# A change to a kernel

A Trainium2 kernel in raw Bass. Each change is traced through the code before it is run; then its result is given, and at the end why.

## The inputs

From the reference program:

~~~python
kernel_name = 'mk_audio_tower_d1_tok_audfeat256_r4_620835'
~~~

The reference program's inputs, by name, type and shape:

~~~text
x: float32 [128, 64, 750]
L0_tok_w: float32 [1, 64]
L0_tok_b: float32 [1]
L0_attn_Q: float32 [8, 32, 64]
L0_attn_K: float32 [8, 32, 64]
L0_attn_VO: float32 [8, 64, 64]
L0_ffn_hl_w: float32 [4, 16, 64]
L0_ffn_hl_b: float32 [4, 16]
L0_ffn_wq: float32 [4, 4, 16, 16]
L0_ffn_wk: float32 [4, 16, 16]
L0_ffn_wv: float32 [4, 16, 16]
L0_ffn_gate_w: float32 [4, 4, 64]
L0_ffn_gate_b: float32 [4, 4]
L0_ffn_ln_g: float32 [16]
L0_ffn_ln_b: float32 [16]
L0_ffn_fc1_w: float32 [16, 16]
L0_ffn_fc1_b: float32 [16]
L0_ffn_fc2_w: float32 [16, 16]
L0_ffn_fc2_b: float32 [16]
L0_ffn_fnorm_g: float32 [16]
L0_ffn_fnorm_b: float32 [16]
L0_ffn_fgate_w: float32 [4, 64]
~~~

## The kernel

This version passes the check below. Parts that the changes do not touch are left out, as marked.

~~~python
from contextlib import ExitStack
import concourse.bass as bass
from concourse import mybir
F32 = mybir.dt.float32
BF16 = mybir.dt.bfloat16
ALU = mybir.AluOpType
ACT = mybir.ActivationFunctionType
AX = mybir.AxisListType
NBATCH, NFEAT, NTIME = 128, 64, 750
KW = 8
NTOK = -(-NTIME // KW)
TP = 96
HEADS, RANK = 8, 32
NH, NE, HD = 4, 4, 16
QB = 32
WIDTH = [QB, 2 * QB, NTOK]
# ... lines 17 to 21 left out
def positive(v):
    return not isinstance(v, int) or v > 0
def exists(m, total):
    return not isinstance(m, int) or 0 <= m < total
def bcast(ap, axis, n):
    ap = ap.unsqueeze(axis)
    shape = list(ap.shape)
    shape[axis] = n
    return ap.broadcast_to(shape)
def audio_tower(nc, x, tok_w, tok_b, attn_q, attn_k, attn_vo, hl_w, hl_b, wq, wk, wv, gate_w, gate_b,
                ln_g, ln_b, fc1_w, fc1_b, fc2_w, fc2_b, fnorm_g, fnorm_b, fgate_w, out):
    with ExitStack() as ctx:
        def sb(name, shape, dt=F32):
            return ctx.enter_context(nc.sbuf_tensor(name, shape, dt))
        def sem(name):
            return ctx.enter_context(nc.semaphore(name))
        psum = ctx.enter_context(nc.psum_tensor("psum", [128, 8, 512], F32))
        ident_w = sb("ident_w", [128, 130])
        ident = ident_w[:, 0:128]
        neg_half = sb("neg_half", [TP, 16])
# ... lines 42 to 48 stand in the diff
        zeroed2 = sem("zeroed2")
        zeroed3 = sem("zeroed3")
        zeroed4 = sem("zeroed4")
        pool_own = sem("pool_own")
        consts_ready = sem("consts_ready")
        tok_loaded = sem("tok_loaded")
# ... lines 55 to 69 stand in the diff
        tok_maxed = sem("tok_maxed")
        tok_shifted = sem("tok_shifted")
# ... lines 72 to 79 left out
        h_pooled = sem("h_pooled")
        x_pairs = x.rearrange("(p two) f t -> p (two f) t", two=2)
# ... lines 82 to 104 stand in the diff
        ln_rstd = sem("ln_rstd")
        ln_done = sem("ln_done")
        at_turned = sem("at_turned")
        at_xT = sem("at_xT")
        at_projected = sem("at_projected")
        at_q = sem("at_q")
        at_scored = sem("at_scored")
        at_maxed = sem("at_maxed")
        at_shifted = sem("at_shifted")
        at_exped = sem("at_exped")
        at_summed = sem("at_summed")
        at_inverted = sem("at_inverted")
        at_normed = sem("at_normed")
        at_pturned = sem("at_pturned")
        at_pT = sem("at_pT")
        at_mixed = sem("at_mixed")
        at_cT = sem("at_cT")
        at_out = sem("at_out")
        at_added = sem("at_added")
# ... lines 124 to 138 stand in the diff
        wk_s = sb("wk_s", [HD, NH, HD])
        wvT = sb("wvT", [HD, NH, HD])
        m_s = sb("m_s", [HD, NH, NE, HD])
        aq = sb("aq", [NFEAT + 1, NE, NH, 32])
        wsx = sb("wsx", [NFEAT + 1, NH, 32])
        wtok = sb("wtok", [NFEAT + 1, 2, NH, HD])
# ... lines 145 to 149 left out
        b1 = sb("b1", [NFEAT, 1])
# ... lines 151 to 161 left out
        q3 = sb("q3", [128, 2, 4, NJ, NE, QB])
        va = sb("va", [TP, 2, 4, NH, 32])
        nz = sb("nz", [TP, 2, 4, NH, HD])
        resid = sb("resid", [TP, NH, HD])
# ... lines 166 to 175 stand in the diff
        gs = sb("gs", [TP, 2, 16])
        gr = sb("gr", [TP, 2, 16])
        yy = sb("yy", [TP, 2, 256])
        st = sb("st", [TP, 2, 2, 4, 16])
# ... lines 180 to 186 stand in the diff
        fo = sb("fo", [TP, 2, 256])
# ... lines 188 to 190 left out
        fm = sb("fm", [TP, 2, 4])
# ... lines 192 to 197 stand in the diff
            y_made y_sum y_cent y_sq y_var y_eps y_rstd y_mul y_gam fx_made r1_fxt r1_fxc r1_fc1 r1_hx h_masked r1_fc2 t_made z_made
            z_sum z_cent z_sq z_var z_eps z_rstd z_mul z_gam fo_made r1_fot r1_foc r1_fl fl_maxed fl_shifted fl_exped
            fl_summed fl_inv fl_w fo_mul ho_made causal_set"""
        S = {n: sem(n) for n in names3.split()}
# ... lines 202 to 208 left out
        F_ = psum[:, 0, :]
        def front_bank(g, e):
            return psum[:, (e + 1) % 4 if isinstance(g, int) and g == 0 else 0, 0:4 * TP]
        SJ = [psum[:, 2, NH * WIDTH[1]:NH * (WIDTH[1] + WIDTH[0])].rearrange("p (n u) -> p n u", n=NH),
              psum[:, 2, 0:NH * WIDTH[1]].rearrange("p (n u) -> p n u", n=NH),
              psum[:, 1, 0:NH * WIDTH[2]].rearrange("p (n u) -> p n u", n=NH)]
        CT = psum[:, 5, 0:NE * TP]
# ... lines 216 to 222 left out
        def _(sp):
# ... lines 224 to 267 left out
            for g2 in range(2):
                sp.wait_ge(out_done[g2], 16 * NQUAD // 2)
        @block.gpsimd
        def _(pool):
            pool.memset(ident_w[:, :], 0.0).then_inc(zeroed, 1)
            pool.memset(neg_half[:, :], -0.5).then_inc(zeroed, 1)
            pool.memset(xs[:, :, NTIME:NTOK * KW], 0.0).then_inc(zeroed, 1)
# ... lines 275 to 278 left out
            pool.affine_select(out=ident, in_=ident, compare_op=ALU.not_equal, fill=1.0,
# ... lines 280 to 286 stand in the diff
                pool.wait_ge(x_weighted_a, p + 1)
                pool.tensor_tensor(w[:, 0:4, :], w[:, 0:4, :], w[:, 4:8, :], ALU.add).then_inc(x_fold, 1)
            def tokens(q):
                for v in range(V1):
                    fold(q, v)
            tokens(0)
            with pool.Fori(1, NPAIR // V1) as q:
                tokens(q)
            def ln_power(g):
                pool.wait_ge(ln_var, g + 1)
# ... lines 297 to 315 stand in the diff
            cA = causA[:, :].rearrange("p (e t) -> p e t", e=NE)
            pool.affine_select(out=cA, in_=cA, compare_op=ALU.not_equal, fill=1.0, base=0,
                               pattern=[[0, NE], [-1, QB]], channel_multiplier=1).then_inc(causal_set, 1)
# ... lines 319 to 327 stand in the diff
            def guard(m, v, g):
                pool.wait_ge(c_normed, m + 1)
                pool.wait_ge(f_va, g + 1)
                o = o3[:, v // 4, v % 4, :, :, :]
                pool.tensor_tensor(o, o, bcast(nz[:, v // 4, v % 4, :, :], 2, NE), ALU.mult).then_inc(c_guarded, 1)
            def gates(g, g2):
                pool.wait_ge(g_inv, g + 1)
                e = ge[:, g2, :].rearrange("p (a e) -> p a e", e=NE)
                pool.tensor_tensor(e, e, bcast(gr[:, g2, :], 2, NE), ALU.mult).then_inc(g_gs, 1)
                pool.wait_ge(g_gs, g + 1)
                o = o3[:, g2, :, :, :, :].rearrange("p b n e d -> p (b n e) d")
                pool.tensor_tensor(o, o, bcast(ge[:, g2, :], 2, HD), ALU.mult).then_inc(g_mul, 1)
            def norm_square(g, g2, k, cent, sq):
                pool.wait_ge(cent, g + 1)
                pool.tensor_tensor(ysq[:, g2, k, :], yc[:, g2, k, :], yc[:, g2, k, :], ALU.mult).then_inc(sq, 1)
# ... lines 343 to 367 left out
            def experts(q):
                for v in range(V2):
# ... lines 370 to 396 left out
                    if v % 4 == 3 and exists(g + 2, NQUAD):
# ... lines 398 to 407 stand in the diff
            experts(3)
            with pool.Fori(4, NBATCH // V2 - 1) as q:
# ... lines 410 to 413 left out
        def _(pe):
            def turn(q, v):
# ... lines 416 to 420 left out
                for k in range(KW):
                    mm = pe.matmul(turned(v % 2)[:, k, 0:130], xs[:, v, k:NTOK * KW:KW], ident_w[:, :],
                                   start=True, stop=True)
                mm.then_inc(x_turned, 1)
# ... lines 425 to 430 left out
            with pe.Fori(1, NPAIR // V1) as q:
                tokens(q)
# ... lines 433 to 442 stand in the diff
                for e in range(NE):
                    c = HD * (NE * n + e)
                    mm = pe.matmul(psum[0:HD, 1, c:c + HD], wq_s[:, n, e, :], wk_s[:, n, :], start=True, stop=True)
            mm.then_inc(w_made, 1)
            pe.wait_ge(w_read, 1)
            for n in range(NH):
                pe.matmul(psum[0:NFEAT + 1, 1, 64 * n:64 * n + 64], whl[:, n, :], m_s[:, n, :, :].rearrange("p e d -> p (e d)"),
                          start=True, stop=True)
                pe.matmul(psum[0:NFEAT + 1, 2, HD * n:HD * n + HD], whl[:, n, :], wvT[:, n, :], start=True, stop=True)
                mm = pe.matmul(psum[0:NFEAT + 1, 2, 64 + HD * n:64 + HD * n + HD], whl[:, n, :], ident[0:HD, 0:HD],
                               start=True, stop=True)
# ... lines 454 to 538 stand in the diff
                    pe.wait_ge(f_qc, 4 * g)
                pe.wait_ge(ln3_done, g + 1)
                pe.transpose(F_[:, 0:TP], xn3[:, 0:2, :].rearrange("p b f -> p (b f)"), ident[0:TP, 0:TP])
                for b in range(1, 4):
                    mm = pe.transpose(F_[0:NFEAT, TP * b:TP * b + TP], xn3[:, b, :], ident[0:TP, 0:TP])
                mm.then_inc(f_turned, 1)
# ... lines 545 to 548 left out
            def front_tok(g, g2):
# ... lines 550 to 553 left out
                mm.then_inc(f_tok, 1)
# ... lines 555 to 640 left out
            def experts(q):
                for v in range(V2):
# ... lines 643 to 692 left out
                    if v % 4 == 1 and more:
                        front_tok(g + 1, f2)
                    rest(19)
                    if v % 4 == 2 and more:
                        front_q(g + 1, f2, 1)
                    if v % 4 == 3 and more:
# ... lines 699 to 714 stand in the diff
            experts(3)
            with pe.Fori(4, NBATCH // V2 - 1) as q:
# ... lines 717 to 720 left out
        def _(act):
# ... lines 722 to 725 left out
            def weigh(q, v):
# ... lines 727 to 735 left out
                ins.then_inc(x_weighted_a, 1)
            def store_h(q, v):
# ... lines 738 to 740 left out
                for b in range(2):
                    ins = act.activation(h[0:NTOK, bass.ds(2 * V1 * q + (2 * v + b), 1), :].rearrange("p o f -> p (o f)"),
                                         x_sum[0:NTOK, v, NFEAT * b:NFEAT * (b + 1)], ACT.Copy,
                                         scale=tok_r[0:NTOK, v, b:b + 1])
                ins.then_inc(h_pooled, 1)
            def tokens(q):
                for v in range(V1):
                    exp_tok(q, v)
                    weigh(q, v)
                    if exists(V1 * q + v - 2, NPAIR):
                        store_h(q if v > 1 else q - 1, (v - 2) % V1)
            tokens(0)
# ... lines 753 to 759 stand in the diff
            act.wait_ge(w_made, 2)
            act.activation(aq[:, :, :, 0:HD].rearrange("p e n d -> p n e d"),
                           psum[0:NFEAT + 1, 1, 0:256].rearrange("p (n e d) -> p n e d", n=NH, e=NE), ACT.Copy).then_inc(w_read, 1)
            act.activation(wtok[:, :, :, :].rearrange("p a n d -> p (a n d)"), psum[0:NFEAT + 1, 2, 0:128], ACT.Copy).then_inc(w_read, 1)
# ... lines 764 to 820 stand in the diff
            def front_diag(g, g2):
                act.wait_ge(f_sx, g + 1)
                for n in range(NH):
                    rows = slice(32 * n, 32 * n + 32)
                    ins = act.activation(sxd[rows, g2, :, n, :], F_[rows, 0:4 * TP].rearrange("p (b t) -> p b t", b=4)[:, :, 0:NTOK],
                                         ACT.Copy)
                ins.then_inc(f_diag, 1)
            def front_q(g, g2, e):
                act.wait_ge(f_q, 4 * g + e + 1)
                act.activation(q3[:, g2, :, :, e, :], front_bank(g, e).rearrange("p (b j t) -> p b j t", b=4, j=NJ),
                               ACT.Copy).then_inc(f_qc, 1)
            def exp3(m, v):
# ... lines 833 to 836 left out
                ins.then_inc(s_exped, 1)
# ... lines 838 to 846 left out
            def experts(q):
                for v in range(V2):
# ... lines 849 to 887 left out
                    if v % 4 == 1 and exists(G13, NQUAD):
                        g2 = (v - 13) // 4 % 2
                        act.wait_ge(r1_fc1, G13 + 1)
                        act.activation(hx[:, g2, :], R1[0:NFEAT, 0:4 * TP], ACT.Relu, bias=b1[:, :]).then_inc(r1_hx, 1)
# ... lines 892 to 897 left out
                    if v % 4 == 2 and more:
                        front_q(g + 1, f2, 1)
                    if v % 4 == 3 and more:
                        front_q(g + 1, f2, 3)
# ... lines 902 to 910 stand in the diff
            experts(0)
# ... lines 912 to 914 left out
            with act.Fori(4, NBATCH // V2 - 1) as q:
# ... lines 916 to 919 left out
        def _(dve):
            def shift_tok(q, v):
                p, v2 = V1 * q + v, v % 2
                dve.wait_ge(x_turned, p + 1)
                s = tok_s[0:NTOK, v2, :].rearrange("p (k b) -> p k b", b=2)
                dve.tensor_scalar(s, turned(v2)[:, :, 128:130], tokb[0:NTOK, :], None, ALU.add).then_inc(tok_scored, 1)
# ... lines 926 to 930 left out
            def weigh(q, v):
# ... lines 932 to 938 left out
                dve.tensor_tensor(xw[0:NTOK, v2, 0:KD, :].rearrange("p k (b f) -> p k b f", b=2),
                                  turned(v2)[:, 0:KD, 0:128].rearrange("p k (b f) -> p k b f", b=2),
                                  bcast(e.rearrange("p (k b) -> p k b", b=2)[:, 0:KD, :], 3, NFEAT), ALU.mult).then_inc(x_weighted, 1)
# ... lines 942 to 944 left out
                dve.reciprocal(tok_r[0:NTOK, v, :], tok_l[0:NTOK, v2, :]).then_inc(tok_inverted, 1)
            def sum_tok(q, v):
                p, v2 = V1 * q + v, v % 2
                dve.wait_ge(x_fold, p + 1)
                dve.tensor_reduce(x_sum[0:NTOK, v, :], xw[0:NTOK, v2, 0:4, :].rearrange("p k c -> p c k"), AX.X,
                                  ALU.add).then_inc(x_summed, 1)
            def tokens(q):
                for v in range(V1):
                    shift_tok(q, v)
# ... lines 954 to 962 stand in the diff
            dve.memset(aq[:, :, :, :], 0.0).then_inc(zeroed3, 1)
# ... lines 964 to 966 left out
            dve.memset(va[:, :, :, :, HD:32], 1.0).then_inc(zeroed4, 1)
# ... lines 968 to 970 left out
            tokens(0)
# ... lines 972 to 978 stand in the diff
                        ins = dve.bn_stats(ln_bn[:, b, :], h[:, bass.ds(4 * g + b, 1), :].rearrange("p o f -> p (o f)"))
# ... lines 980 to 1045 stand in the diff
                    ins = dve.bn_stats(l3_bn[:, b, :], h[:, bass.ds(4 * g + b, 1), :].rearrange("p o f -> p (o f)"))
                ins.then_inc(ln3_stat, 1)
                dve.wait_ge(ln3_stat, g + 1)
                dve.memset(spot[:, :], 0.0)
                for b in range(4):
                    ins = dve.bn_aggr(l3_mv[:, b, :], l3_bn[:, b, :])
                ins.then_inc(ln3_agg, 1)
                dve.wait_ge(ln3_agg, g + 1)
                dve.tensor_scalar(l3_ve[:, 0:4], l3_mv[:, 0:4, 1], EPS_LN, None, ALU.add).then_inc(ln3_var, 1)
# ... lines 1055 to 1156 left out
            def experts(q):
                for v in range(V2):
# ... lines 1159 to 1200 left out
                        norm3(m - 2, (v - 2) % V2, 2 * q + (v - 2) // 4)
                    if v % 4 == 3 and exists(g + 2, NQUAD):
# ... lines 1203 to 1215 stand in the diff
            experts(2)
            experts(3)
            with dve.Fori(4, NBATCH // V2 - 1) as q:
# ... lines 1219 to 1239 left out
~~~

## The check

Each version is built for the chip and then run in the instruction-level simulator with its race detector on. The run must end, and the outputs must be finite and agree with the reference within bounds. A version can fail by a data race, a semaphore race, a deadlock, NaN or inf, wrong values, a read of memory that it has not written, or a refusal by the build. The simulator fills memory that was never written with NaN and refuses most reads of bytes that still belong to an earlier tile.

## Change 1, to the kernel above

~~~diff
--- before.py
+++ after.py
@@ -42,7 +42,7 @@
         tokb = sb("tokb", [TP, 1])
         q_w = sb("q_w", [RANK, HEADS, NFEAT])
         k_w = sb("k_w", [RANK, HEADS, NFEAT])
-        g_w = sb("g_w", [128, HEADS * NFEAT])
+        g_w = sb("g_w", [128, 2, 128])
         vo_w = sb("vo_w", [128, HEADS // 2, NFEAT])
         h = sb("h", [TP, NBATCH, NFEAT])
         zeroed = sem("zeroed")
@@ -55,15 +55,12 @@
         attn_loaded = sem("attn_loaded")
         NPAIR = NBATCH // 2
         V1 = 4
-        xs = sb("xs", [128, V1, NTOK * KW])
         tok_s = sb("tok_s", [TP, 2, 2 * KW])
         tok_m = sb("tok_m", [TP, 2, 2])
         tok_d = sb("tok_d", [TP, 2, 2 * KW])
         tok_e = sb("tok_e", [TP, 2, 2 * KW])
         tok_l = sb("tok_l", [TP, 2, 2])
         tok_r = sb("tok_r", [TP, V1, 2])
-        xw = sb("xw", [TP, 2, KW, 128])
-        x_sum = sb("x_sum", [TP, V1, 128])
         x_loaded = [sem(f"x_loaded{i}") for i in range(V1)]
         x_turned = sem("x_turned")
         tok_scored = sem("tok_scored")
@@ -82,23 +79,27 @@
         def turned(v2):
             return psum[0:NTOK, 4 * v2:4 * v2 + 4, :].rearrange("p a (two c) -> p (a two) c", two=2)
         V2 = 8
+        V4 = 4
         NQUAD = NBATCH // 4
         HP = HEADS // 2
         NT = 3
+        TB = 32
         ln_bn = sb("ln_bn", [TP, 4, 6])
         ln_mv = sb("ln_mv", [TP, 4, 2])
         ln_ve = sb("ln_ve", [TP, 4])
         ln_rs = sb("ln_rs", [TP, 4])
         spot = sb("spot", [1, 1])
-        xn = sb("xn", [TP, 2, 4, 2, NFEAT])
-        xT = sb("xT", [128, 2, 4, 2, NTOK])
-        qs = sb("qs", [128, 2, 4, HP, TP])
-        mx = sb("mx", [128, 2, NT, 2])
-        pl = sb("pl", [128, 2, NT, 2])
-        pr = sb("pr", [128, 4, NT, 2])
-        pu = sb("pu", [128, 4, NT, 2, NTOK])
-        pT = sb("pT", [NTOK, 2, HP * TP])
-        cT = sb("cT", [128, 2, HP, TP])
+        xc = sb("xc", [TP, 4, NFEAT])
+        xn = sb("xn", [TP, V4, 4, 2, NFEAT])
+        xT = sb("xT", [128, 2, 4, TP])
+        kp = sb("kp", [128, 2, 4, HP, TP])
+        mx = sb("mx", [128, NT, 2, HP])
+        pl = sb("pl", [128, NT, 2, HP])
+        pr = sb("pr", [128, NT, 2, HP])
+        pu = sb("pu", [128, NT, 2, HP, NTOK])
+        pT = sb("pT", [NTOK, 2, 2, HP, NT, 4, TB])
+        cT = sb("cT", [128, 4, HP, TP])
+        ln_cent = sem("ln_cent")
         ln_stat = sem("ln_stat")
         ln_agg = sem("ln_agg")
         ln_var = sem("ln_var")
@@ -124,15 +125,18 @@
         g_made = sem("g_made")
         g_ready = sem("g_ready")
         at_Q = psum[:, 0, 0:4 * TP].rearrange("p (b t) -> p b t", b=4)
-        def at_S(v):
-            s = psum[:, 1 + 2 * (v % 2):3 + 2 * (v % 2), :].rearrange("p a (two c) -> p (a two) c", two=2)
-            return s[:, 0:NT, 0:2 * NTOK]
-        def at_proj(g, hp):
-            bank = hp if isinstance(g, int) and g == 0 else 0
-            return psum[:, bank, 0:4 * TP].rearrange("p (b t) -> p b t", b=4)[:, :, 0:NTOK]
-        at_P = psum[0:NTOK, 5, 0:NT * 128]
-        at_C = psum[:, 6, 0:HP * TP]
-        at_O = psum[0:TP, 7, 0:NFEAT]
+        def at_proj(half):
+            return psum[:, 7 * half, 0:4 * TP].rearrange("p (b t) -> p b t", b=4)
+        def at_bank(slot, par):
+            return psum[:, 1 + 2 * slot + par, 0:HP * NTOK]
+        def at_S(slot):
+            return psum[:, 1 + 2 * slot:3 + 2 * slot, 0:HP * NTOK].rearrange("p a (h u) -> p a h u", h=HP)
+        def at_P(ring):
+            return psum[0:NTOK, 5 + ring, :]
+        def at_C(ring):
+            return psum[:, 5 + ring, 0:HP * TP]
+        def at_O(half):
+            return psum[0:TP, 6, 0:2 * NFEAT]
         NJ = 3
         whl = sb("whl", [HD, NH, NFEAT + 1])
         wq_s = sb("wq_s", [HD, NH, NE, HD])
@@ -166,10 +170,7 @@
         mx3 = sb("mx3", [128, 2, NJ, NH])
         pu3 = sb("pu3", [128, 2, NH, NJ, NTOK])
         ct3 = sb("ct3", [128, NE, TP])
-        pT3 = sb("pT3", [NTOK, NH, NE, NJ, QB])
         r3 = sb("r3", [TP, 2, NH * NE])
-        o3 = sb("o3", [TP, 2, 4, NH, NE, HD])
-        oT = sb("oT", [128, 2, 4, TP])
         gl = sb("gl", [TP, 2, 64])
         ge = sb("ge", [TP, 2, 64])
         gm = sb("gm", [TP, 2, 16])
@@ -180,7 +181,6 @@
         yc = sb("yc", [TP, 2, 2, 256])
         ysq = sb("ysq", [TP, 2, 2, 256])
         fx = sb("fx", [TP, 2, 256])
-        fxT = sb("fxT", [NFEAT, 2, 4 * TP])
         hx = sb("hx", [NFEAT, 2, 4 * TP])
         hxm = sb("hxm", [NFEAT + 1, 2, 4 * TP])
         ft = sb("ft", [TP, 2, 256])
@@ -192,6 +192,14 @@
         fs = sb("fs", [TP, 2, 4])
         fr = sb("fr", [TP, 2, 4])
         ho = sb("ho", [TP, 2, 256])
+        with ExitStack() as early:
+            xs = early.enter_context(nc.sbuf_tensor("xs", [128, V1, NTOK * KW], F32))
+            xw = early.enter_context(nc.sbuf_tensor("xw", [TP, 2, KW, 128], F32))
+            x_sum = early.enter_context(nc.sbuf_tensor("x_sum", [TP, V1, 128], F32))
+        pT3 = sb("pT3", [NTOK, NH, NE, NJ, QB])
+        o3 = sb("o3", [TP, 2, 4, NH, NE, HD])
+        oT = sb("oT", [128, 2, 4, TP])
+        fxT = sb("fxT", [NFEAT, 2, 4 * TP])
         names3 = """ff_loaded w_made w_read ln3_stat ln3_agg ln3_var ln3_rstd ln3_done f_turned f_xT f_sx f_diag
             f_tok f_va f_q f_qc f_resid s_scored s_maxed s_shifted s_exped p_turned p_copied p_mixed c_copied c_turned c_inv c_normed
             c_guarded r0_turned r0_copied r0_gated g_added g_maxed g_shifted g_exped g_summed g_inv g_gs g_mul g_sum
@@ -280,7 +288,7 @@
                                base=0, pattern=[[-1, 128]], channel_multiplier=1).then_inc(pool_own, 1)
             pool.wait_ge(pool_own, 1)
             pool.memset(h[64:TP, :, :], 0.0).then_inc(zeroed2, 1)
-            pool.wait_ge(zeroed2, 4)
+            pool.wait_ge(zeroed2, 1)
             def fold(q, v):
                 p, w = V1 * q + v, xw[0:NTOK, v % 2, :, :]
                 pool.wait_ge(x_weighted, p + 1)
@@ -297,19 +305,36 @@
                 if positive(g):
                     pool.wait_ge(ln_done, g)
                 pool.tensor_tensor(ln_rs[:, 0:4], ln_ve[:, 0:4], neg_half[:, 0:4], ALU.pow).then_inc(ln_rstd, 1)
-            def norm_p(m, v):
-                pool.wait_ge(at_inverted, m + 1)
-                p = pu[:, v % 4, :, :, :].rearrange("p a b u -> p (a b) u")
-                pool.tensor_tensor(p, p, bcast(pr[:, v % 4, :, :].rearrange("p a b -> p (a b)"), 2, NTOK),
+            def ln_apply(g, r):
+                pool.wait_ge(ln_agg, g + 1)
+                pool.tensor_tensor(xc[:, :, :], h[:, bass.ds(4 * g, 4), :], bcast(ln_mv[:, :, 0], 2, NFEAT),
+                                   ALU.subtract).then_inc(ln_cent, 1)
+                pool.wait_ge(ln_cent, g + 1)
+                pool.wait_ge(ln_rstd, g + 1)
+                if positive(4 * (g - V4)):
+                    pool.wait_ge(at_mixed, 4 * (g - V4) + 4)
+                elif not isinstance(g, int) or g == V4:
+                    pool.wait_ge(at_mixed, 4)
+                for a in range(2):
+                    ins = pool.tensor_tensor(xn[:, r, :, a, :], xc[:, :, :], bcast(ln_rs[:, :], 2, NFEAT), ALU.mult)
+                ins.then_inc(ln_done, 1)
+            def norm_p(s, j):
+                pool.wait_ge(at_inverted, s + 1)
+                p = pu[:, j, :, :, :].rearrange("p a b u -> p (a b) u")
+                pool.tensor_tensor(p, p, bcast(pr[:, j, :, :].rearrange("p a b -> p (a b)"), 2, NTOK),
                                    ALU.mult).then_inc(at_normed, 1)
-            def attention(q):
-                for v in range(V2):
-                    m, g = V2 * q + v, 2 * q + v // 4
-                    if exists(m - 1, NBATCH):
-                        norm_p(m - 1, (v - 1) % V2)
-                    if v % 4 == 0 and exists(g + 1, NQUAD):
-                        ln_power(g + 1)
-            ln_power(0)
+            def attention(g, r):
+                for j in range(NT):
+                    s = NT * g + j
+                    if exists(s - 1, NT * NQUAD):
+                        norm_p(s - 1, (j - 1) % NT)
+                    if j == 1 and exists(g + 2, NQUAD):
+                        ln_power(g + 2)
+                    if j == 2 and exists(g + 2, NQUAD):
+                        ln_apply(g + 2, (r + 2) % V4)
+            for g in range(2):
+                ln_power(g)
+                ln_apply(g, g)
             pool.memset(causA[:, :], 0.0).then_inc(causal_set, 1)
             pool.memset(causB[:, :, :], 0.0).then_inc(causal_set, 1)
             pool.wait_ge(causal_set, 2)
@@ -319,9 +344,11 @@
             pool.affine_select(out=causB[:, :, :], in_=causB[:, :, :], compare_op=ALU.is_ge, fill=MASKED, base=0,
                                pattern=[[0, NH], [-1, QB]], channel_multiplier=1).then_inc(causal_set, 1)
             pool.wait_ge(causal_set, 4)
-            attention(0)
-            with pool.Fori(1, NBATCH // V2 - 1) as q:
-                attention(q)
+            for r in range(V4):
+                attention(r, r)
+            with pool.Fori(1, NQUAD // V4 - 1) as q:
+                for r in range(V4):
+                    attention(V4 * q + r, r)
             def power3(g):
                 pool.wait_ge(ln3_var, g + 1)
                 pool.tensor_tensor(l3_rs[:, 0:4], l3_ve[:, 0:4], neg_half[:, 0:4], ALU.pow).then_inc(ln3_rstd, 1)
@@ -398,10 +425,13 @@
                         power3(g + 2)
                     for s in (12, 18, 21, 8, 11, 17):
                         rest(s)
+            for r in range(V4 - 1):
+                attention(NQUAD - V4 + r, r)
             power3(0)
             power3(1)
-            attention(NBATCH // V2 - 1)
-            attention(NBATCH // V2)
+            attention(NQUAD - 1, V4 - 1)
+            attention(NQUAD, 0)
+            attention(NQUAD + 1, 1)
             experts(0)
             experts(1)
             experts(2)
@@ -433,10 +463,13 @@
             pe.wait_ge(x_weighted, NPAIR - 1)
             pe.wait_ge(x_weighted_a, NPAIR - 1)
             pe.wait_ge(attn_loaded, 16 * 4)
-            pe.wait_ge(zeroed2, 4)
-            for hd in range(HEADS):
-                mm = pe.matmul(psum[0:NFEAT, 0, NFEAT * hd:NFEAT * (hd + 1)], q_w[:, hd, :], k_w[:, hd, :],
-                               start=True, stop=True)
+            pe.wait_ge(zeroed2, 1)
+            for half in range(2):
+                for i in range(2):
+                    for par in range(2):
+                        hd = 2 * (2 * i + half) + par
+                        mm = pe.matmul(psum[64 * half:64 * half + 64, 0, 64 * (2 * i + par):64 * (2 * i + par) + 64],
+                                       k_w[:, hd, :], q_w[:, hd, :], start=True, stop=True)
             mm.then_inc(g_made, 1)
             pe.wait_ge(ff_loaded, FF_LOADS)
             for n in range(NH):
@@ -454,85 +487,125 @@
             mm.then_inc(w_made, 1)
             pe.wait_ge(w_read, 4)
             pe.wait_ge(g_ready, 1)
-            def turn_x(g, g2):
+            def turn_x(g, r):
                 pe.wait_ge(ln_done, g + 1)
                 if positive(4 * g):
                     pe.wait_ge(at_q, 4 * g)
                 for b in range(4):
-                    mm = pe.transpose(at_Q[:, b, :], xn[:, g2, b, :, :].rearrange("p a f -> p (a f)"), ident[0:TP, 0:TP])
+                    mm = pe.transpose(at_Q[:, b, :], xn[:, r, b, :, :].rearrange("p a f -> p (a f)"), ident[0:TP, 0:TP])
                 mm.then_inc(at_turned, 1)
-            def project(g, g2, hp):
-                if hp == 0:
+            def project(g, r, i):
+                if i == 0:
                     pe.wait_ge(at_xT, g + 1)
-                elif positive(g):
-                    pe.wait_ge(at_q, 4 * g + hp)
-                pe.matmul(at_proj(g, hp), g_w[:, 128 * hp:128 * (hp + 1)], xT[:, g2, :, 0, :],
-                          start=True, stop=True).then_inc(at_projected, 1)
-            def score(m, g, v):
-                b, g2 = v % 4, v // 4
+                else:
+                    pe.wait_ge(at_q, 4 * g + 2)
+                for half in range(2):
+                    rows = slice(64 * half, 64 * half + 64)
+                    mm = pe.matmul(at_proj(half), g_w[rows, i, :], xT[rows, r % 2, :, :], start=True, stop=True)
+                mm.then_inc(at_projected, 1)
+            def score_room(g, j):
+                s = NT * g + j
+                if j == 0:
+                    pe.wait_ge(at_q, 4 * g + 4)
+                if positive(s - 1):
+                    pe.wait_ge(at_shifted, s - 1)
+            def score(g, r, j):
+                for b in range(4):
+                    for par in range(2):
+                        rows = slice(64 * par, 64 * par + 64)
+                        mm = pe.matmul(at_bank((r + j) % 2, par)[TB * b:TB * b + TB, :],
+                                       xT[rows, r % 2, b, TB * j:TB * j + TB], kp[rows, r % 2, b, :, 0:NTOK],
+                                       start=True, stop=True)
+                mm.then_inc(at_scored, 1)
+            def turn_p(s, j, par, ring):
+                pe.wait_ge(at_normed, s + 1)
+                if positive(2 * s + par - 1):
+                    pe.wait_ge(at_pT, 2 * s + par - 1)
+                for hp in range(HP):
+                    mm = pe.transpose(at_P(ring)[:, 128 * hp:128 * hp + 128], pu[:, j, par, hp, :], ident)
+                mm.then_inc(at_pturned, 1)
+            def mix(g, r, b, ring):
                 if b == 0:
-                    pe.wait_ge(at_q, 4 * g + 4)
-                if positive(m - 1):
-                    pe.wait_ge(at_shifted, m - 1)
-                q = qs[:, g2, b, :, :].rearrange("p a t -> p (a t)")
-                for t in range(NT):
-                    mm = pe.matmul(at_S(v)[:, t, :], q[:, 128 * t:128 * (t + 1)],
-                                   xT[:, g2, b, :, :].rearrange("p a u -> p (a u)"), start=True, stop=True)
-                mm.then_inc(at_scored, 1)
-            def turn_p(m, v, par):
-                pe.wait_ge(at_normed, m + 1)
-                if positive(2 * m + par):
-                    pe.wait_ge(at_pT, 2 * m + par)
-                for t in range(NT):
-                    mm = pe.transpose(at_P[:, 128 * t:128 * (t + 1)], pu[:, v % 4, t, par, :], ident)
-                mm.then_inc(at_pturned, 1)
-            def mix(m, v, par):
-                pe.wait_ge(at_pT, 2 * m + par + 1)
-                if par == 0 and positive(m):
-                    pe.wait_ge(at_cT, m)
-                pe.matmul(at_C[64 * par:64 * par + 64, :], xn[0:NTOK, v // 4, v % 4, 0, :], pT[:, par, :],
-                          start=True, stop=True).then_inc(at_mixed, 1)
-            def give_out(m, v):
-                pe.wait_ge(at_cT, m + 1)
-                if positive(m):
-                    pe.wait_ge(at_added, m)
-                for hp in range(HP):
-                    mm = pe.matmul(at_O, cT[:, v % 2, hp, :], vo_w[:, hp, :], start=(hp == 0), stop=(hp == HP - 1))
+                    pe.wait_ge(at_pT, 2 * NT * g + 2 * NT)
+                elif b == 1 and exists(g + 1, NQUAD):
+                    pe.wait_ge(at_pT, 2 * NT * g + 2 * NT + 1)
+                elif b == 2:
+                    pe.wait_ge(at_cT, 4 * g + 2)
+                elif b == 3:
+                    pe.wait_ge(at_cT, 4 * g + 1)
+                    if exists(g + 1, NQUAD):
+                        pe.wait_ge(at_pT, 2 * NT * g + 2 * NT + 2)
+                for par in range(2):
+                    mm = pe.matmul(at_C(ring)[64 * par:64 * par + 64, :], xn[0:NTOK, r, b, 0, :],
+                                   pT[:, r % 2, par, :, :, b, :], start=True, stop=True)
+                mm.then_inc(at_mixed, 1)
+            def give_out(g, half):
+                pe.wait_ge(at_cT, 4 * g + 4)
+                if half == 1:
+                    pe.wait_ge(at_added, 2 * g + 1)
+                for b in (2 * half, 2 * half + 1):
+                    for hp in range(HP):
+                        mm = pe.matmul(at_O(half)[:, NFEAT * (b % 2):NFEAT * (b % 2) + NFEAT], cT[:, b, hp, :], vo_w[:, hp, :],
+                                       start=(hp == 0), stop=(hp == HP - 1))
                 mm.then_inc(at_out, 1)
-            def attention(q):
-                for v in range(V2):
-                    m, g, g2 = V2 * q + v, 2 * q + v // 4, (v // 4 + 1) % 2
-                    more = exists(g + 1, NQUAD)
-                    v2, v3 = (v - 2) % V2, (v - 3) % V2
-                    if exists(m - 2, NBATCH):
-                        turn_p(m - 2, v2, 0)
-                    if v % 4 == 3 and more:
-                        project(g + 1, g2, 1)
-                    if exists(m, NBATCH):
-                        score(m, g, v)
-                    if exists(m - 2, NBATCH):
-                        turn_p(m - 2, v2, 1)
-                    if v % 4 == 2 and more:
-                        turn_x(g + 1, g2)
-                    if v % 4 == 3 and more:
-                        project(g + 1, g2, 2)
-                    if exists(m - 3, NBATCH):
-                        give_out(m - 3, v3)
-                    if v % 4 == 2 and more:
-                        project(g + 1, g2, 0)
-                    if v % 4 == 3 and more:
-                        project(g + 1, g2, 3)
-                    if exists(m - 2, NBATCH):
-                        mix(m - 2, v2, 0)
-                        mix(m - 2, v2, 1)
+            def attention(g, r):
+                more, now, before, past = (exists(g + d, NQUAD) for d in (1, 0, -1, -2))
+                s, r1, b1 = NT * g, (r + 1) % V4, (r - 1) % V4
+                if now:
+                    score_room(g, 0)
+                if more:
+                    turn_x(g + 1, r1)
+                if now:
+                    score(g, r, 0)
+                if before:
+                    turn_p(s - 2, 1, 0, 0)
+                if past:
+                    give_out(g - 2, 0)
+                if before:
+                    if past:
+                        pe.wait_ge(at_cT, 4 * (g - 2) + 4)
+                    turn_p(s - 2, 1, 1, 0)
+                if now:
+                    score_room(g, 1)
+                if more:
+                    project(g + 1, r1, 0)
+                if now:
+                    score(g, r, 1)
+                if past:
+                    give_out(g - 2, 1)
+                if before:
+                    turn_p(s - 1, 2, 0, 0)
+                if more:
+                    project(g + 1, r1, 1)
+                if now:
+                    score_room(g, 2)
+                if before:
+                    if past:
+                        pe.wait_ge(at_added, 2 * (g - 2) + 2)
+                    turn_p(s - 1, 2, 1, 1)
+                if now:
+                    score(g, r, 2)
+                    turn_p(s, 0, 0, 0)
+                if before:
+                    mix(g - 1, b1, 0, 1)
+                    mix(g - 1, b1, 1, 0)
+                if now:
+                    if before:
+                        pe.wait_ge(at_cT, 4 * (g - 1) + 1)
+                    turn_p(s, 0, 1, 1)
+                if before:
+                    mix(g - 1, b1, 2, 0)
+                    mix(g - 1, b1, 3, 1)
             turn_x(0, 0)
-            for hp in range(HP):
-                project(0, 0, hp)
+            for i in range(2):
+                project(0, 0, i)
             pe.wait_ge(x_weighted, NPAIR)
             pe.wait_ge(x_weighted_a, NPAIR)
-            attention(0)
-            with pe.Fori(1, NBATCH // V2 - 1) as q:
-                attention(q)
+            for r in range(V4):
+                attention(r, r)
+            with pe.Fori(1, NQUAD // V4 - 1) as q:
+                for r in range(V4):
+                    attention(V4 * q + r, r)
             pe.wait_ge(causal_set, 4)
             def front_turn(g, g2):
                 if positive(g):
@@ -699,16 +772,18 @@
                         front_q(g + 1, f2, 3)
                     if exists(m - 1, NBATCH):
                         mix3(m - 1, (v - 1) % V2)
-            attention(NBATCH // V2 - 1)
+            for r in range(V4):
+                attention(NQUAD - V4 + r, r)
             pe.wait_ge(at_q, HP * NQUAD)
             front_turn(0, 0)
-            attention(NBATCH // V2)
+            attention(NQUAD, 0)
             front_sx(0, 0)
+            attention(NQUAD + 1, 1)
             front_tok(0, 0)
-            pe.wait_ge(at_shifted, NBATCH)
+            pe.wait_ge(at_shifted, NT * NQUAD)
             for e in range(NE):
                 front_q(0, 0, e)
-            pe.wait_ge(at_added, NBATCH)
+            pe.wait_ge(at_added, 2 * NQUAD)
             experts(0)
             experts(1)
             experts(2)
@@ -753,7 +828,8 @@
             with act.Fori(1, NPAIR // V1) as q:
                 tokens(q)
             act.wait_ge(g_made, 1)
-            act.activation(g_w[0:NFEAT, :], psum[0:NFEAT, 0, :], ACT.Copy, scale=float(NFEAT) ** -0.5).then_inc(g_ready, 1)
+            act.activation(g_w[:, :, :].rearrange("p i c -> p (i c)"), psum[:, 0, 0:256], ACT.Copy,
+                           scale=float(NFEAT) ** -0.5).then_inc(g_ready, 1)
             act.wait_ge(w_made, 1)
             act.activation(m_s[:, :, :, :].rearrange("p n e d -> p (n e d)"), psum[0:HD, 1, 0:256], ACT.Copy,
                            scale=float(HD) ** 0.5).then_inc(w_read, 1)
@@ -764,57 +840,69 @@
             act.activation(wsx[:, :, 0:HD], psum[0:NFEAT + 1, 2, 64:128].rearrange("p (n d) -> p n d", n=NH), ACT.Copy).then_inc(w_read, 1)
             store_h(NPAIR // V1 - 1, V1 - 2)
             store_h(NPAIR // V1 - 1, V1 - 1)
-            def copy_xT(g, g2):
+            def copy_xT(g, r):
                 act.wait_ge(at_turned, g + 1)
-                for par in range(2):
-                    rows = slice(64 * par, 64 * par + 64)
-                    ins = act.activation(xT[rows, g2, :, par, :], at_Q[rows, :, 0:NTOK], ACT.Copy)
-                ins.then_inc(at_xT, 1)
-            def copy_q(g, g2, hp):
-                act.wait_ge(at_projected, 4 * g + hp + 1)
-                act.activation(qs[:, g2, :, hp, 0:NTOK], at_proj(g, hp), ACT.Copy).then_inc(at_q, 1)
-            def exp_s(m, v):
-                act.wait_ge(at_shifted, m + 1)
-                p = pu[:, v % 4, :, :, :].rearrange("p a b u -> p (a b u)")
+                act.activation(xT[:, r % 2, :, :].rearrange("p b t -> p (b t)"),
+                               at_Q.rearrange("p b t -> p (b t)"), ACT.Copy).then_inc(at_xT, 1)
+            def copy_k(g, r, i):
+                act.wait_ge(at_projected, 2 * g + i + 1)
+                for half in range(2):
+                    act.activation(kp[:, r % 2, :, 2 * i + half, :], at_proj(half), ACT.Copy).then_inc(at_q, 1)
+            def exp_s(s, j):
+                act.wait_ge(at_shifted, s + 1)
+                p = pu[:, j, :, :, :].rearrange("p a b u -> p (a b u)")
                 act.activation(p, p, ACT.Exp).then_inc(at_exped, 1)
-            def copy_pT(m, par):
-                act.wait_ge(at_pturned, 2 * m + par + 1)
-                if positive(2 * m + par - 1):
-                    act.wait_ge(at_mixed, 2 * m + par - 1)
-                act.activation(pT[:, par, :], at_P, ACT.Copy).then_inc(at_pT, 1)
-            def copy_cT(m, v):
-                act.wait_ge(at_mixed, 2 * m + 2)
-                if positive(m - 1):
-                    act.wait_ge(at_out, m - 1)
-                act.activation(cT[:, v % 2, :, :].rearrange("p a t -> p (a t)"), at_C, ACT.Copy).then_inc(at_cT, 1)
-            def attention(q):
-                for v in range(V2):
-                    m, g, g2 = V2 * q + v, 2 * q + v // 4, (v // 4 + 1) % 2
-                    more = exists(g + 1, NQUAD)
-                    if exists(m - 2, NBATCH):
-                        copy_pT(m - 2, 0)
-                    if exists(m - 3, NBATCH):
-                        copy_cT(m - 3, (v - 3) % V2)
-                    if v % 4 == 3 and more:
-                        copy_q(g + 1, g2, 1)
-                    if exists(m - 2, NBATCH):
-                        copy_pT(m - 2, 1)
-                    if v % 4 == 2 and more:
-                        copy_xT(g + 1, g2)
-                    if v % 4 == 3 and more:
-                        copy_q(g + 1, g2, 2)
-                    if v % 4 == 3 and more:
-                        copy_q(g + 1, g2, 3)
-                    if v % 4 == 2 and more:
-                        copy_q(g + 1, g2, 0)
-                    if exists(m, NBATCH):
-                        exp_s(m, v)
+            def copy_pT(g, r, j, par, ring):
+                s = NT * g + j
+                act.wait_ge(at_pturned, 2 * s + par + 1)
+                if j == 0 and par == 0 and exists(g - 2, NQUAD):
+                    act.wait_ge(at_mixed, 4 * (g - 2) + 4)
+                act.activation(pT[:, r % 2, par, :, j, :, :].rearrange("p h b t -> p h (b t)"),
+                               at_P(ring).rearrange("p (h c) -> p h c", h=HP), ACT.Copy).then_inc(at_pT, 1)
+            def copy_cT(g, b, ring):
+                act.wait_ge(at_mixed, 4 * g + b + 1)
+                if b == 0 and positive(2 * g):
+                    act.wait_ge(at_out, 2 * g)
+                act.activation(cT[:, b, :, :].rearrange("p a t -> p (a t)"), at_C(ring), ACT.Copy).then_inc(at_cT, 1)
+            def attention(g, r):
+                more, now, before = (exists(g + d, NQUAD) for d in (1, 0, -1))
+                s, r1, b1 = NT * g, (r + 1) % V4, (r - 1) % V4
+                if before:
+                    exp_s(s - 1, 2)
+                if more:
+                    copy_xT(g + 1, r1)
+                if before:
+                    copy_pT(g - 1, b1, 1, 0, 0)
+                    copy_pT(g - 1, b1, 1, 1, 0)
+                if more:
+                    copy_k(g + 1, r1, 0)
+                if now:
+                    exp_s(s, 0)
+                if before:
+                    copy_pT(g - 1, b1, 2, 0, 0)
+                if more:
+                    copy_k(g + 1, r1, 1)
+                if before:
+                    copy_pT(g - 1, b1, 2, 1, 1)
+                if now:
+                    exp_s(s + 1, 1)
+                    copy_pT(g, r, 0, 0, 0)
+                if before:
+                    copy_cT(g - 1, 0, 1)
+                    copy_cT(g - 1, 1, 0)
+                if now:
+                    copy_pT(g, r, 0, 1, 1)
+                if before:
+                    copy_cT(g - 1, 2, 0)
+                    copy_cT(g - 1, 3, 1)
             copy_xT(0, 0)
-            for hp in range(HP):
-                copy_q(0, 0, hp)
-            attention(0)
-            with act.Fori(1, NBATCH // V2 - 1) as q:
-                attention(q)
+            for i in range(2):
+                copy_k(0, 0, i)
+            for r in range(V4):
+                attention(r, r)
+            with act.Fori(1, NQUAD // V4 - 1) as q:
+                for r in range(V4):
+                    attention(V4 * q + r, r)
             def front_xT(g):
                 act.wait_ge(f_turned, g + 1)
                 act.activation(x3T[0:NFEAT, :, :].rearrange("p b t -> p (b t)"), F_[0:NFEAT, 0:4 * TP], ACT.Copy).then_inc(f_xT, 1)
@@ -902,9 +990,11 @@
                     rest(19)
                     rest(7)
                     rest(20)
-            attention(NBATCH // V2 - 1)
+            for r in range(V4):
+                attention(NQUAD - V4 + r, r)
             front_xT(0)
-            attention(NBATCH // V2)
+            attention(NQUAD, 0)
+            attention(NQUAD + 1, 1)
             front_diag(0, 0)
             for e in range(NE):
                 front_q(0, 0, e)
@@ -954,9 +1044,6 @@
                     if exists(V1 * q + v - 2, NPAIR):
                         sum_tok(q if v > 1 else q - 1, (v - 2) % V1)
                     weigh(q, v)
-            dve.memset(xT[:, :, :, :, :], 0.0).then_inc(zeroed2, 1)
-            dve.memset(qs[:, :, :, :, NTOK:TP], 0.0).then_inc(zeroed2, 1)
-            dve.memset(g_w[64:128, :], 0.0).then_inc(zeroed2, 1)
             dve.memset(gT[:, :, :], 0.0).then_inc(zeroed3, 1)
             dve.memset(fc1[:, :], 0.0).then_inc(zeroed3, 1)
             dve.memset(fc2[:, :], 0.0).then_inc(zeroed3, 1)
@@ -972,7 +1059,7 @@
             with dve.Fori(1, NPAIR // V1) as q:
                 tokens(q)
             dve.wait_ge(h_pooled, 2)
-            dve.wait_ge(zeroed2, 4)
+            dve.wait_ge(zeroed2, 1)
             def ln_stats(g, part):
                 if part == 0:
                     for b in range(4):
@@ -980,66 +1067,56 @@
                     ins.then_inc(ln_stat, 1)
                 else:
                     dve.wait_ge(ln_stat, g + 1)
+                    if positive(g):
+                        dve.wait_ge(ln_done, g)
                     dve.memset(spot[:, :], 0.0)
                     for b in range(4):
                         ins = dve.bn_aggr(ln_mv[:, b, :], ln_bn[:, b, :])
                     ins.then_inc(ln_agg, 1)
                     dve.wait_ge(ln_agg, g + 1)
                     dve.tensor_scalar(ln_ve[:, 0:4], ln_mv[:, 0:4, 1], EPS_LN, None, ALU.add).then_inc(ln_var, 1)
-            def ln_apply(g, g2):
-                dve.wait_ge(ln_rstd, g + 1)
-                if positive(8 * (g - 1)):
-                    dve.wait_ge(at_mixed, 8 * (g - 1))
-                for b in range(4):
-                    ins = dve.tensor_scalar(xn[:, g2, b, :, :], h[:, bass.ds(4 * g + b, 1), :].broadcast_to([TP, 2, NFEAT]),
-                                            ln_mv[:, b, 0:1], ln_rs[:, b:b + 1], ALU.subtract, ALU.mult)
-                ins.then_inc(ln_done, 1)
-            def shift(m, v):
-                s = at_S(v).rearrange("p a (b u) -> p a b u", b=2)
-                dve.wait_ge(at_scored, m + 1)
-                dve.tensor_reduce(mx[:, v % 2, :, :], s, AX.X, ALU.max).then_inc(at_maxed, 1)
-                dve.wait_ge(at_maxed, m + 1)
-                if positive(2 * (m - 4) + 2):
-                    dve.wait_ge(at_pturned, 2 * (m - 4) + 2)
-                dve.tensor_tensor(pu[:, v % 4, :, :, :], s, bcast(mx[:, v % 2, :, :], 3, NTOK), ALU.subtract)\
-                   .then_inc(at_shifted, 1)
-            def sums(m, v):
-                dve.wait_ge(at_exped, m + 1)
-                dve.tensor_reduce(pl[:, v % 2, :, :], pu[:, v % 4, :, :, :], AX.X, ALU.add).then_inc(at_summed, 1)
-                dve.wait_ge(at_summed, m + 1)
-                if positive(m - 3):
-                    dve.wait_ge(at_normed, m - 3)
-                dve.reciprocal(pr[:, v % 4, :, :], pl[:, v % 2, :, :]).then_inc(at_inverted, 1)
-            def add_out(m):
-                dve.wait_ge(at_out, m + 1)
-                hm = h[:, bass.ds(m, 1), :].rearrange("p o f -> p (o f)")
-                dve.tensor_tensor(hm, at_O, hm, ALU.add).then_inc(at_added, 1)
-            def attention(q):
-                for v in range(V2):
-                    m, g, g2 = V2 * q + v, 2 * q + v // 4, (v // 4 + 1) % 2
-                    more = exists(g + 1, NQUAD)
-                    if v % 4 == 2 and more:
-                        ln_apply(g + 1, g2)
-                    if exists(m - 1, NBATCH):
-                        sums(m - 1, (v - 1) % V2)
-                    if exists(m, NBATCH):
-                        shift(m, v)
-                    if v % 4 == 3 and exists(g + 2, NQUAD):
-                        ln_stats(g + 2, 0)
-                    if v % 4 == 0 and more:
-                        ln_stats(g + 1, 1)
-                    if exists(m - 3, NBATCH):
-                        add_out(m - 3)
+            def shift(s, r, j):
+                sc = at_S((r + j) % 2)
+                dve.wait_ge(at_scored, s + 1)
+                dve.tensor_reduce(mx[:, j, :, :], sc, AX.X, ALU.max).then_inc(at_maxed, 1)
+                dve.wait_ge(at_maxed, s + 1)
+                if positive(2 * (s - NT) + 2):
+                    dve.wait_ge(at_pturned, 2 * (s - NT) + 2)
+                dve.tensor_tensor(pu[:, j, :, :, :], sc, bcast(mx[:, j, :, :], 3, NTOK), ALU.subtract).then_inc(at_shifted, 1)
+            def sums(s, j):
+                dve.wait_ge(at_exped, s + 1)
+                dve.tensor_reduce(pl[:, j, :, :], pu[:, j, :, :, :], AX.X, ALU.add).then_inc(at_summed, 1)
+                dve.wait_ge(at_summed, s + 1)
+                if positive(s - NT + 1):
+                    dve.wait_ge(at_normed, s - NT + 1)
+                dve.reciprocal(pr[:, j, :, :], pl[:, j, :, :]).then_inc(at_inverted, 1)
+            def add_out(g, half):
+                dve.wait_ge(at_out, 2 * g + half + 1)
+                hm = h[:, bass.ds(4 * g + 2 * half, 2), :]
+                dve.tensor_tensor(hm, at_O(half).rearrange("p (b f) -> p b f", b=2), hm, ALU.add).then_inc(at_added, 1)
+            def attention(g, r):
+                for j in range(NT):
+                    s = NT * g + j
+                    if exists(s, NT * NQUAD):
+                        shift(s, r, j)
+                    if exists(s - 1, NT * NQUAD):
+                        sums(s - 1, (j - 1) % NT)
+                    if j < 2 and exists(g - 2, NQUAD):
+                        add_out(g - 2, j)
+                    if j < 2 and exists(g + 2, NQUAD):
+                        ln_stats(g + 2, j)
             ln_stats(0, 0)
             ln_stats(0, 1)
             sum_tok(NPAIR // V1 - 1, V1 - 2)
             sum_tok(NPAIR // V1 - 1, V1 - 1)
-            ln_apply(0, 0)
             dve.wait_ge(h_pooled, NPAIR)
             ln_stats(1, 0)
-            attention(0)
-            with dve.Fori(1, NBATCH // V2 - 1) as q:
-                attention(q)
+            ln_stats(1, 1)
+            for r in range(V4):
+                attention(r, r)
+            with dve.Fori(1, NQUAD // V4 - 1) as q:
+                for r in range(V4):
+                    attention(V4 * q + r, r)
             dve.wait_ge(ff_loaded, FF_LOADS)
             def stats3(g):
                 for b in range(4):
@@ -1203,13 +1280,16 @@
                         stats3(g + 2)
                     for s in (8, 21, 20, 14, 13, 7, 18, 12, 16, 15, 10, 9):
                         rest(s)
-            dve.wait_ge(at_added, 8)
+            for r in range(V4 - 1):
+                attention(NQUAD - V4 + r, r)
+            dve.wait_ge(at_added, 4)
             stats3(0)
             apply3(0)
             stats3(1)
-            attention(NBATCH // V2 - 1)
-            attention(NBATCH // V2)
-            dve.wait_ge(at_added, NBATCH)
+            attention(NQUAD - 1, V4 - 1)
+            attention(NQUAD, 0)
+            attention(NQUAD + 1, 1)
+            dve.wait_ge(at_added, 2 * NQUAD)
             front_va(0, 0)
             experts(0)
             experts(1)
~~~

### Trace

1. The diff in order.
- Declarations: `g_w` becomes [128,2,128]; `xs`, `xw`, `x_sum` move into an `early` stack that closes before `pT3`, `o3`, `oT`, `fxT` are allocated.
- Buffers: `xc`, `xn` (4 deep), `xT`, `kp`, `mx`, `pl`, `pr`, `pu`, `pT`, `cT` get new shapes; semaphore `ln_cent` is new.
- PSUM map: `at_Q` bank 0, `at_proj` banks 0 and 7, scores banks 1 to 4, `at_P(ring)` and `at_C(ring)` banks 5 and 6, `at_O` bank 6.
- Pool: `zeroed2` wait 4 becomes 1; `ln_apply` moves here; `norm_p` runs per step s = 3g + j.
- PE: new g product, `project`, `score`, `turn_p`, `mix`, `give_out` and order.
- ACT: `copy_xT`, `copy_k`, `exp_s`, `copy_pT`, `copy_cT` and order.
- DVE: three memsets leave; `shift`, `sums`, `add_out` run per step or half quad.
- Tails: the last quads and the waits on `at_added`, `at_shifted`.

2. Space. `xs` 12032 + `xw` 8192 + `x_sum` 2048 = 22272 bytes. `pT3` 6144 + `o3` 8192 + `oT` 3072 + `fxT` 3072 = 20480, so the second set lies inside the first. The other changes: `pT` +21504, `xn` +4096, `cT` +3072, `xc` +1024, `xT` -2944, `g_w` -1024. Net growth is about 5 KiB plus the 1792 bytes by which the early area exceeds the overlay. The full total cannot be formed, as many declarations are left out.

3. Do the removed memsets leave unwritten reads? `xT` is now written at all 96 columns from `at_Q`, whose transposes cover `TP` rows of `xn`. Those come from `h`, whose rows 64:96 pool zeroes. `kp` takes all 96 columns. `g_w` takes `psum[:, 0, 0:256]`, filled on both 64-row halves at columns 64*(2i+par) = 0, 64, 128, 192. `zeroed2` is incremented once now, and all three printed waits ask for 1. Closed.

4. Algebra. The product `k_w, q_w` gives rows fk, columns fq; the projection contracts fk, giving `kp` with rows 64*par + fq at hp = 2i + half. The score contracts fq with `xT` and gives [t, u] at partitions 32b. Head 2*hp + par matches the old layout. Width 4*94 = 376 columns fits one bank. Row tiles: par 0 always writes bank 1 or 3, par 1 bank 2 or 4, and the projection halves write banks 0 and 7, so two row tiles do not meet in a bank. Closed.

5. Bank 7 at the start: pair 63 used `turned(1)`, banks 4 to 7, and `project(0,0,0)` precedes the wait `x_weighted, NPAIR`. But it waits `at_xT` 1, which ACT posts after its own weighing of pair 63. It also follows `ln_done` 1, which needs DVE's `ln_agg` 1, issued after DVE's tokens. The Trainium skill (PSUM page) calls the ScalarE and VectorE queues strict FIFO. No failure is taken from this.

6. Start up, by hand. `project(0,0,1)` waits `at_q` 2, from the two copies of i = 0. PE attention(0): `score_room(0,0)` needs `at_q` 4; `turn_x(1)` needs `ln_done` 2, which pool's prologue gives after DVE's `ln_stats(1,1)`. Score 0, project(1,0), score 1, project(1,1) on `at_q` 6, score 2 on `at_shifted` 1. `turn_p(0,0,0,0)` needs `at_normed` 1, from pool j = 1 after DVE sums(0) at its j = 1. All of these arrive. ACT's order (copy_xT, copy_k, exp 0, copy_k, exp 1, copy k0, copy k1) fits it. No deadlock up to attention(1).

7. Score slots. `(r+j)%2` equals s%2, and score s waits `at_shifted` s-1, meaning shift s-2 has ended. Two slots, closed.

8. The ring for transposed probabilities. Number the turns k = 2s + par. The printed calls give, within a quad: k0 ring 0, k1 ring 1, k2 ring 0, k3 ring 0, k4 ring 0, k5 ring 1. The guard is `pe.wait_ge(at_pT, 2 * s + par - 1)`, that is `at_pT` >= k-1, which proves copies 0 to k-2 have ended. Is that enough where two successive turns use one ring?
Attention(1), s = 3: `turn_p(s - 2, 1, 0, 0)` is k = 2, needs `at_normed` 2 and `at_pT` 1, writes all 512 columns of bank 5. Next, with `past` false, comes `turn_p(s - 2, 1, 1, 0)`, k = 3: `at_normed` 2 (already met) and `at_pT` 2, met by the copies of k0 and k1. It writes bank 5 again.

9. What orders ACT's read of k2 before that write? ACT's `copy_pT(0, 0, 1, 0, 0)` waits `at_pturned` 3 and reads `at_P(0)`, bank 5; its end raises `at_pT` to 3. PE asks for 2 only. No instruction stands between the two turns when `past` is false. ACT must also pass `exp_s(2, 2)` and `copy_xT(2)` first, and neither wait of k3 depends on this copy. PE write and ACT read of bank 5 are unordered. The skill's PSUM page says TensorE against ScalarE on one bank and quadrant collides, and that access must be guarded by bank.

10. Does a later trip repair it? For g >= 2, `give_out(g-2,0)` and `at_cT` >= 4(g-2)+4 stand between. ACT posts that count at the end of attention(g-1), before it copies k2 in attention(g). So it does not cover k2 either. The next turn, k4 in ring 0, waits `at_pT` >= 3 of its quad, which covers k2 but not k3, again on the same bank. project(g+1, ., 1) between them waits `at_q` 4(g+1)+2, whose copy comes after `copy_pT(..., 1, 1, 0)` in ACT's order, so that pair closes. The k2 to k3 pair stays open on each quad.

11. Bank 5 across calls. `mix(g-2, ., 2, 0)` is issued late in attention(g-1), and ACT's `copy_cT(g-2, 2, 0)` reads bank 5 after its copy of k1. In attention(g) k2 waits `at_pT` for k0 only, and `at_normed` for step 1, whose exp ACT does earlier. No wait proves that cT copy ended: a second unordered pair, first at g = 2.

12. Remaining: `mix` b = 2 waits `at_cT` 4g+2 and b = 3 waits 4g+1, which match rings 0 and 1. `at_O` in bank 6 is freed by `at_added` before k5. The final counts 2*NQUAD and 3*NQUAD match the increments.

13. Weighing. The first fault met is k3 over k2 in bank 5 in attention(1), where PE's guard is one count short for a reused ring; it needs no rare timing, since both guards of k3 are met at once. The step 11 race follows. Wrong values would be a consequence, but the detector should report the unordered write and read first. No earlier hang was found, and the space total remains only a small doubt. A data race is forecast.

Verdict before the run: it fails with a data race (chance of passing: 4 in 100).

### Result

The version failed with a data race.

~~~text
PsumBankConflict: PSUM bank conflict (core 0): Activation READ(psum) and the earlier PE WRITE(psum) both use PSUM bank 5, partitions 0-31, and nothing orders them: the earlier instruction is PE instruction #616 and engine Activation is only synchronized with PE instructions through #612.
Prior Instruction I-1395 :  PE Matmult out=[dt.float32@psum_set+2944:[[4096, 94], [1, 128]]] in=[dt.float32@ident_w_set:[[130, 128], [1, 128]], dt.float32@pu_set+1410:[[2256, 128], [1, 94]]] start_tensor_calc=True stop_tensor_calc=True is_transpose=True tile_size=(128, 128) tile_position=(0, 0)  update:S[at_pturned]++1
Current Instruction I-5686 : ACT Activation wait:S[at_pturned]>=3 out=[dt.float32@pT_set+128:[[6144, 94], [384, 4], [1, 128]]] in=[dt.float32@psum_set+2560:[[4096, 94], [1, 512]], 0, 1, 0] func=ActivationFunctionType.Copy  update:S[at_pT]++1
~~~

## Trying a fix

Steps 8 to 11 found this fault: in the message, Activation reads bank 5 for `at_pturned` 3 (turn k2) while k3 may already be overwriting it. PE needs the count `2 * s + par` on ring 0; step 11's k2 also needs `at_cT`.

~~~diff
--- before.py
+++ after.py
@@ -520,6 +520,6 @@
             def turn_p(s, j, par, ring):
                 pe.wait_ge(at_normed, s + 1)
-                if positive(2 * s + par - 1):
-                    pe.wait_ge(at_pT, 2 * s + par - 1)
+                if positive(2 * s + par - ring):
+                    pe.wait_ge(at_pT, 2 * s + par - ring)
                 for hp in range(HP):
                     mm = pe.transpose(at_P(ring)[:, 128 * hp:128 * hp + 128], pu[:, j, par, hp, :], ident)
@@ -559,4 +559,6 @@
                     score(g, r, 0)
                 if before:
+                    if past:
+                        pe.wait_ge(at_cT, 4 * (g - 2) + 3)
                     turn_p(s - 2, 1, 0, 0)
                 if past:
~~~

Every ring 0 turn now follows all earlier copies; ring 1 keeps its looser count, enough for k1 and k5. The new `at_cT` wait frees bank 5 of the third context. ACT reaches each awaited copy using only PE work issued earlier, so no cycle of waits appears. What remains is a fault hidden behind this one, in the tails or in the reused early area, where left-out lines decide. A pass is likely. Chance of passing: 80 in 100.

The patched version passed the check.

The pass confirms the two edits together; neither was tested alone, nor was the patched version run on a chip. The patch cures the fault but orders a little more than needed: "PE needs the count `2 * s + par` on ring 0" holds for k3 and k4. For k0 and k2 one less suffices, so k0 gives up its overlap with the copy of k5 from bank 6.

## Why change 1 failed

A matmul write and a ScalarE read in one bank and quadrant need a semaphore between them; the Trainium skill's PSUM page says so. Before the change a single `at_P` bank was guarded by the full count `2 * m + par`.

On a chip the page reports error 1004 and wrong read data; the write can also replace k2's values before they are copied, so a chip is exposed too (not run).

The trace in hindsight. The forecast was right, by the real cause; steps 8 and 9 decided it.

Step 10 is false in "between them waits `at_q` 4(g+1)+2 ... so that pair closes": `project(g + 1, r1, 1)` is issued after `turn_p(s - 1, 2, 0, 0)`. Of the two projections only `project(g + 1, r1, 0)` lies between, and its `at_xT` wait does not cover the copy of k3. The k3 to k4 pair was open, and the patched version closes it with the full count on ring 0.

Step 2 is false in "about 5 KiB plus the 1792 bytes": growth 25824 (with `mx` and `pl` at +48 each, which the step leaves out) less 20480 saved is 5344, the 1792 already inside. The build fitted.

Step 11's second race is right by the code, though no run showed it; the patched version closes it with `at_cT` 4*(g-2)+3 before k2.

To carry over. When one PSUM bank becomes a ring, write down the bank of each successive turn and check that each reuse is ordered after the copy of that bank's last content, be it a turn or another product; a count relaxed by one is enough only where neighbouring turns use different banks or another wait covers the copy.
